# A change to a kernel

A Trainium2 kernel in Tile for eight cores. Each change is traced through the code before it is run; then its result is given, and at the end why.

## The inputs

From the reference program:

~~~python
kernel_name = 'mk_decoder_postln_d1_seqx_r4_5496be'
~~~

The reference program's inputs, by name, type and shape, before any split over the cores:

~~~text
x: bfloat16 [8, 112, 512]
ctx_1024: bfloat16 [8, 375, 256]
L0_attn_wq: bfloat16 [512, 512]
L0_attn_wk: bfloat16 [512, 512]
L0_attn_wv: bfloat16 [512, 512]
L0_attn_wo: bfloat16 [512, 512]
L0_xattn_Wq: bfloat16 [512, 2048]
L0_xattn_Wk: bfloat16 [256, 2048]
L0_xattn_Wv: bfloat16 [256, 2048]
L0_xattn_Wo: bfloat16 [2048, 512]
L0_xattn_gq: bfloat16 [128]
L0_xattn_gk: bfloat16 [128]
L0_ffn_gate_w: bfloat16 [8, 512]
L0_ffn_gate_bias: bfloat16 [8]
L0_ffn_shared_gw: bfloat16 [1408, 512]
L0_ffn_shared_dw: bfloat16 [512, 704]
L0_ffn_up_w: bfloat16 [8, 704, 512]
L0_ffn_down_w: bfloat16 [8, 512, 352]
~~~

## The kernel

This version passes the check below.

~~~python
from contextlib import ExitStack
import concourse.bass as bass
import concourse.tile as tile
from concourse import mybir
from concourse.replica_groups import get_cc_xor_peer_info, get_hbm_peer
F32 = mybir.dt.float32
BF = mybir.dt.bfloat16
U32 = mybir.dt.uint32
ALU = mybir.AluOpType
ACTF = mybir.ActivationFunctionType
AX = mybir.AxisListType
ENG = mybir.EngineType
T = 112
D = 512
H = 16
HD = 32
XD = 128
KV = 375
CD = 256
E_ = 8
EH = 4
HID = 352
HS = 704
KT = [(0, 128), (128, 128), (256, 119)]
NEG = -1.0e30
MESH = ("core_a", "core_b", "hbm")
def input_shard_spec():
    return {
        "x": (MESH, None, None),
        "ctx_1024": (MESH, None, None),
        "L0_ffn_up_w": ("hbm", None, None),
        "L0_ffn_down_w": ("hbm", None, None),
    }
def kernel(tc, ins, outs):
    nc = tc.nc
    ins = {k: v[tuple(slice(None) for _ in v.shape)] for k, v in ins.items()}
    outs = [o[tuple(slice(None) for _ in o.shape)] for o in outs]
    x_d = ins["x"][0]
    ctx_d = ins["ctx_1024"][0]
    out_d = outs[0]
    with (
        tc.sbuf_pool(name="const", bufs=1) as cp,
        tc.sbuf_pool(name="wts", bufs=1) as wp,
        tc.sbuf_pool(name="act", bufs=1) as ap,
        tc.sbuf_pool(name="work", bufs=2) as kp,
        tc.psum_pool(name="ps", bufs=1) as pp,
        tc.manual_schedule(engines={ENG.PE, ENG.Activation, ENG.DVE, ENG.SP}),
        ExitStack() as stack,
    ):
        def bank(tag, bufs):
            def alloc(shape, dt=F32):
                return pp.tile(shape, dt, tag=tag, bufs=bufs, name="ps_" + tag)
            return alloc
        sc, mm, ac, py = bank("sc", 3), bank("mm", 2), bank("ac", 2), bank("py", 1)
        mmul = nc.tensor.matmul
        dve, act = nc.vector, nc.scalar
        act.preload_act_table_set("natural_log_exp_and_others")
        load = nc.sync.dma_start
        x_sb = ap.tile([T, D], BF, name="x_sb")
        load(out=x_sb[:], in_=x_d)
        ctx_sb = ap.tile([128, 3, CD], BF, name="ctx_sb")
        load(out=ctx_sb[:, 0:2, :], in_=ctx_d[0:256, :].rearrange("(t p) c -> p t c", p=128))
        load(out=ctx_sb[0:119, 2, :], in_=ctx_d[256:375, :])
        w_attn = wp.tile([128, 4, 4, D], BF, name="w_attn", tag="w_attn")
        wT = {n: w_attn[:, i] for i, n in enumerate(("wq", "wk", "wv", "wo"))}
        for n in ("wq", "wk", "wv"):
            load(out=wT[n], in_=ins["L0_attn_" + n], transpose=True)
        Wk = wp.tile([128, 2, 2048], BF, name="Wk")
        load(out=Wk[:], in_=ins["L0_xattn_Wk"].rearrange("(c p) n -> p c n", p=128))
        load(out=wT["wo"], in_=ins["L0_attn_wo"], transpose=True)
        Wq = []
        for i in range(2):
            w = wp.tile([128, 4, 1024], BF, name=f"Wq{i}")
            load(out=w[:], in_=ins["L0_xattn_Wq"][:, 1024 * i:1024 * i + 1024].rearrange("(c p) n -> p c n", p=128))
            Wq.append(w)
        Wv = wp.tile([128, 2, 2048], BF, name="Wv")
        load(out=Wv[:], in_=ins["L0_xattn_Wv"].rearrange("(c p) n -> p c n", p=128))
        Wo = wp.tile([128, 16, D], BF, name="Wo")
        load(out=Wo[:], in_=ins["L0_xattn_Wo"].rearrange("(c p) n -> p c n", p=128))
        gwT = wp.tile([128, 4, 2 * HS], BF, name="gwT")
        load(out=gwT[:], in_=ins["L0_ffn_shared_gw"], transpose=True)
        dwT = wp.tile([128, 6, D], BF, name="dwT")
        dw = ins["L0_ffn_shared_dw"]
        load(out=dwT[:, 0:5, :], in_=dw[:, 0:640], transpose=True)
        load(out=dwT[:, 5:6, :], in_=dw[:, 576:704], transpose=True)
        upT = []
        dnT = wp.tile([128, 3, EH * D], BF, name="dnT")
        dsrc = ins["L0_ffn_down_w"].rearrange("e c h -> (e c) h")
        for i in range(2):
            u = wp.tile([128, 4, 2 * HS], BF, name=f"upT{i}", tag="w_attn" if i else "upT0")
            load(out=u[:], in_=ins["L0_ffn_up_w"][2 * i:2 * i + 2].rearrange("e h c -> (e h) c"), transpose=True)
            upT += [u[:, :, 0:HS], u[:, :, HS:2 * HS]]
            if i == 0:
                load(out=dnT[:, 0:2, :], in_=dsrc[:, 0:256], transpose=True)
                load(out=dnT[:, 2:3, :], in_=dsrc[:, 224:352], transpose=True)
        warm = cp.tile([128, 512], BF, name="warm")
        dve.memset(warm[:], 0.0)
        ident = cp.tile([128, 128], BF, name="ident")
        dve.memset(ident[:], 0.0)
        nc.gpsimd.affine_select(
            out=ident[:], in_=ident[:], compare_op=ALU.not_equal, fill=1.0, base=0,
            pattern=[[-1, 128]], channel_multiplier=1,
        )
        mq = cp.tile([T, 4, T], BF, name="mq")
        dve.memset(mq[:], 0.0)
        nc.gpsimd.affine_select(
            out=mq[:], in_=mq[:], compare_op=ALU.is_ge, fill=NEG, base=32,
            pattern=[[0, 4], [-1, T]], channel_multiplier=1,
        )
        mk = cp.tile([T, 4, T], BF, name="mk")
        dve.memset(mk[:], 0.0)
        nc.gpsimd.affine_select(
            out=mk[:], in_=mk[:], compare_op=ALU.is_ge, fill=NEG, base=32,
            pattern=[[0, 4], [1, T]], channel_multiplier=-1,
        )
        eps = cp.tile([128, 2], F32, name="eps")
        dve.memset(eps[:, 0:1], 1e-5)
        dve.memset(eps[:, 1:2], 128e-5)
        ones = cp.tile([128, 128], BF, name="ones")
        dve.memset(ones[:], 1.0)
        nm1 = ap.tile([T, 128], BF, name="nm1")
        dve.memset(nm1[:], 0.0)
        rk = ap.tile([128, 2, 3, 2, 128], BF, name="rk")
        dve.memset(rk[:], 0.0)
        v1 = ap.tile([T, H, HD + 1], BF, name="v1")
        nc.gpsimd.memset(v1[:, :, HD:HD + 1], 1.0)
        gq = cp.tile([128, 1], BF, name="gq")
        gk = cp.tile([128, 1], BF, name="gk")
        nc.gpsimd.dma_start(out=gq[:], in_=ins["L0_xattn_gq"].unsqueeze(1))
        nc.gpsimd.dma_start(out=gk[:], in_=ins["L0_xattn_gk"].unsqueeze(1))
        gate_sb = cp.tile([E_, D], BF, name="gate_sb")
        nc.gpsimd.dma_start(out=gate_sb[:], in_=ins["L0_ffn_gate_w"])
        gbias = cp.tile([T, E_], BF, name="gbias")
        nc.gpsimd.dma_start(out=gbias[:], in_=ins["L0_ffn_gate_bias"].partition_broadcast(T))
        iota8 = cp.tile([T, E_], F32, name="iota8")
        nc.gpsimd.iota(iota8[:], pattern=[[1, E_]], base=0, channel_multiplier=0,
                       allow_small_or_imprecise_dtypes=True)
        g2 = cp.tile([128, 1], F32, name="g2")
        nc.gpsimd.tensor_tensor(out=g2[:], in0=gq[:], in1=gk[:], op=ALU.mult)
        libw = cp.tile([128, 8], BF, name="libw")
        nc.gpsimd.partition_broadcast(libw[:], warm[0:1, 0:8])
        my_e = (dve.partition_id() & 1) * EH
        def keep_warm(p, n):
            for _ in range(n):
                mmul(p[:], warm[:, 0:128], warm[:], start=True, stop=True, skip_group_check=True)
        keep_warm(mm([128, 512]), 8)
        def transposes(p, src, rows, chunks):
            for c in chunks:
                nc.tensor.transpose(p[:, c, :], src[0:rows, c * 128:(c + 1) * 128], ident[0:rows, 0:rows])
        ctxT = ap.tile([128, 2, 384], BF, name="ctxT")
        k2 = ap.tile([128, H, 384], BF, name="k2", tag="k2")
        pss = {}
        def ctx_T(t):
            k0, n = KT[t]
            p = mm([128, 2, 128], BF)
            for c in range(2):
                nc.tensor.transpose(p[:, c, 0:n], ctx_sb[0:n, t, c * 128:(c + 1) * 128], ident[0:n, 0:n])
            dve.tensor_copy(out=ctxT[:, :, k0:k0 + n], in_=p[:, :, 0:n])
        sqs = {}
        def K(*hs):
            for h in hs:
                p = mm([128, KV])
                for c in range(2):
                    mmul(p[:], Wk[:, c, h * 128:(h + 1) * 128], ctxT[:, c, 0:KV], start=(c == 0), stop=(c == 1))
                act.copy(out=k2[:, h, 0:KV], in_=p[:])
        def ksq(*hs):
            for h in hs:
                sqs[h] = kp.tile([128, KV], BF, name="sq", bufs=4)
                dve.tensor_tensor(out=sqs[h][:], in0=k2[:, h, 0:KV], in1=k2[:, h, 0:KV], op=ALU.mult)
        def kss(*hs):
            for h in hs:
                hf, j = divmod(h, 8)
                if j == 0:
                    pss[hf] = sc([128, 3, 8])
                sq = sqs.pop(h)
                for t, (k0, n) in enumerate(KT):
                    mmul(pss[hf][0:n, t, j:j + 1], sq[:, k0:k0 + n], ones[:, 0:1], start=True, stop=True, skip_group_check=True)
        def krsq(hf):
            lr = kp.tile([128, 3, 8], F32, name="lr")
            for t0, t1, n in ((0, 2, 128), (2, 3, 119)):
                act.activation(out=lr[0:n, t0:t1], in_=pss[hf][0:n, t0:t1], func=ACTF.Ln, scale=1.0 / XD, bias=eps[0:n, 0:1])
                act.activation(
                    out=rk[0:n, hf, t0:t1].rearrange("p t s (i z) -> p t s i z", i=4)[:, :, :, :, 0:1],
                    in_=lr[0:n, t0:t1].rearrange("p t (i s z) -> p t s i z", s=2, z=1), func=ACTF.Exp, scale=-0.5)
        rb = {}
        def krT(hf):
            prk = mm([128, 2, 384], BF)
            for s in range(2):
                for t, (k0, n) in enumerate(KT):
                    nc.tensor.transpose(prk[:, s, k0:k0 + n], rk[0:n, hf, t, s, :], ident[0:n, 0:n])
            rkT = kp.tile([128, 2, 384], BF, name="rkT")
            dve.tensor_copy(out=rkT[:, :, 0:KV], in_=prk[:, :, 0:KV])
            for i in range(4):
                r = rb[4 * hf + i] = ap.tile([128, 2, KV], BF, name=f"rb{hf}{i}")
                nc.gpsimd.partition_broadcast(r[:], rkT[32 * i:32 * i + 1, :, 0:KV])
        def ln_stats(r):
            st = kp.tile([T, 6], F32, name="st")
            mv = kp.tile([T, 2], F32, name="mv")
            dve.bn_stats(out=st[:], in_=r[:])
            dve.bn_aggr(out=mv[:], in_=st[:])
            return mv
        def ln_rstd(mv):
            rstd = kp.tile([T, 1], F32, name="rstd")
            act.activation(out=rstd[:], in_=mv[:, 1:2], func=ACTF.Ln, bias=eps[0:T, 0:1])
            act.activation(out=rstd[:], in_=rstd[:], func=ACTF.Exp, scale=-0.5)
            return rstd
        def ln_out(o, r, mv, rstd):
            dve.tensor_scalar(out=o, in0=r[:], scalar1=mv[:, 0:1], scalar2=rstd[:], op0=ALU.subtract, op1=ALU.mult)
        xT = ap.tile([128, 4, T], BF, name="xT")
        p = ac([128, 4, T], BF)
        transposes(p, x_sb, T, range(4))
        dve.tensor_copy(out=xT[:], in_=p[:])
        ctx_T(0)
        ctx_T(1)
        qT = ap.tile([128, 4, T], BF, name="qT")
        kT = ap.tile([128, 4, T], BF, name="kT")
        pq = sc([128, 4, T])
        for m in range(4):
            for c in range(4):
                mmul(pq[:, m, :], wT["wq"][:, c, m * 128:(m + 1) * 128], xT[:, c, :], start=(c == 0), stop=(c == 3))
        dve.tensor_scalar(out=qT[:], in0=pq[:], scalar1=HD ** -0.5, scalar2=None, op0=ALU.mult)
        ctx_T(2)
        keep_warm(mm([128, 512]), 3)
        pk = sc([128, 4, T])
        for m in range(4):
            for c in range(4):
                mmul(pk[:, m, :], wT["wk"][:, c, m * 128:(m + 1) * 128], xT[:, c, :], start=(c == 0), stop=(c == 3))
        act.copy(out=kT[:], in_=pk[:])
        S = [sc([T, 4, T]), sc([T, 4, T]), sc([T, 4, T]), py([T, 4, T])]
        for c in range(4):
            for i in range(4):
                r = slice(32 * i, 32 * i + 32)
                mmul(S[i][:, c, :], qT[r, c, :], kT[r, c, :], start=(c == 0), stop=False, skip_group_check=True)
        for i in range(4):
            mmul(S[i][:, :, 33:T], ident[0:T, 0:T], mq[:, :, 33:T], start=False, stop=True, skip_group_check=True)
            dve.tensor_reduce(out=nm1[:, 4 * i:4 * i + 4], in_=S[i][:], axis=AX.X, op=ALU.max, negate=True)
        pv = ac([T, D])
        for c in range(4):
            mmul(pv[:], xT[:, c, :], wT["wv"][:, c, :], start=(c == 0), stop=(c == 3))
        act.copy(out=v1[:, :, 0:HD], in_=pv[:].rearrange("p (h d) -> p h d", h=H))
        P1 = ap.tile([T, 4, 4, T], BF, name="P1")
        ST = [sc([T, 4, T]), sc([T, 4, T]), sc([T, 4, T]), py([T, 4, T])]
        for i in range(4):
            r = slice(32 * i, 32 * i + 32)
            for c in range(4):
                mmul(ST[i][:, c, :], kT[r, c, :], qT[r, c, :], start=(c == 0), stop=False, skip_group_check=True)
        pnm = ac([128, T], BF)
        nc.tensor.transpose(pnm[:], nm1[:], ident[0:T, 0:T])
        nmT = kp.tile([128, T], BF, name="nmT")
        dve.tensor_copy(out=nmT[:], in_=pnm[:])
        for i in range(4):
            mmul(ST[i][:, :, 0:79], ident[0:T, 0:T], mk[:, :, 0:79], start=False, stop=False, skip_group_check=True)
        for i in range(4):
            for c in range(4):
                mmul(ST[i][:, c, :], ident[:, 4 * i + c:4 * i + c + 1].to_broadcast([128, T]), nmT[:],
                     start=False, stop=True, skip_group_check=True)
            act.activation(out=P1[:, i], in_=ST[i][:], func=ACTF.Exp)
        K(0, 1)
        o1 = ap.tile([T, D], BF, name="o1")
        o1v = o1[:].rearrange("p (h d) -> p h d", h=H)
        o1T = ap.tile([128, 4, T], BF, name="o1T")
        po = [ac([T, 8, HD + 1]), ac([T, 8, HD + 1])]
        for i in range(4):
            for c in range(4):
                h = 4 * c + i
                mmul(po[c // 2][:, h % 8, :], P1[:, i, c, :], v1[:, h, :], start=(i == 0 and c % 2 == 0), stop=(i == 3), skip_group_check=True)
        for half in range(2):
            rs = kp.tile([T, 8, 1], F32, name="rs")
            dve.reciprocal(out=rs[:], in_=po[half][:, :, HD:HD + 1])
            dve.tensor_tensor(out=o1v[:, 8 * half:8 * half + 8, :], in0=po[half][:, :, 0:HD],
                              in1=rs[:].to_broadcast([T, 8, HD]), op=ALU.mult)
        K(2, 3)
        py1 = py([T, D])
        mmul(py1[:], ident[0:T, 0:T], x_sb[:], start=True, stop=False)
        p = ac([128, 4, T], BF)
        transposes(p, o1, T, range(4))
        dve.tensor_copy(out=o1T[:], in_=p[:])
        ksq(0, 1, 2, 3)
        K(4)
        for c in range(4):
            mmul(py1[:], o1T[:, c, :], wT["wo"][:, c, :], start=False, stop=(c == 3))
        mv1 = ln_stats(py1)
        K(5)
        kss(0, 1, 2, 3)
        rstd1 = ln_rstd(mv1)
        ksq(4)
        x1b = ap.tile([T, D], BF, name="x1b")
        ln_out(x1b[:], py1, mv1, rstd1)
        K(6, 7)
        kss(4)
        p = ac([128, 4, T], BF)
        transposes(p, x1b, T, range(4))
        x1T = ap.tile([128, 4, T], BF, name="x1T")
        dve.tensor_copy(out=x1T[:], in_=p[:])
        q2, sqq, pqs, rq, Pn, PT, PC, o2T = {}, {}, {}, {}, {}, {}, {}, {}
        def Qa(g):
            p = pqs[g] = sc([128, 4, T])
            for j in range(4):
                h = (4 * g + j) % 8
                for c in range(4):
                    mmul(p[:, j, :], Wq[g // 2][:, c, h * 128:(h + 1) * 128], x1T[:, c, :], start=(c == 0), stop=(c == 3))
            sqq[g] = kp.tile([128, 4, T], BF, name="sqq")
            act.activation(out=sqq[g][:], in_=p[:], func=ACTF.Square)
            q2[g] = kp.tile([128, 4, T], BF, name="q2", bufs=3)
            dve.tensor_scalar(out=q2[g][:], in0=p[:], scalar1=g2[:], scalar2=None, op0=ALU.mult)
        def Qb(g):
            ps = mm([T, 4])
            for j in range(4):
                mmul(ps[:, j:j + 1], sqq[g][:, j, :], ones[:, 0:1], start=True, stop=True, skip_group_check=True)
            rq[g] = kp.tile([T, 4], F32, name="rq", bufs=3)
            act.activation(out=rq[g][:], in_=ps[:], func=ACTF.Ln, bias=eps[0:T, 1:2])
            act.activation(out=rq[g][:], in_=rq[g][:], func=ACTF.Exp, scale=-0.5)
        smax, ssum = {}, {}
        def Sx(g, jj):
            if jj == 0:
                smax[g] = kp.tile([T, 4], F32, name="smax")
                ssum[g] = kp.tile([T, 4], F32, name="ssum")
                Pn[g] = kp.tile([T, 4, KV], BF, name="Pn")
            js = (2 * jj, 2 * jj + 1)
            sn = {}
            for j in js:
                s = sc([T, KV])
                mmul(s[:], q2[g][:, j, :], k2[:, 4 * g + j, 0:KV], start=True, stop=True)
                sn[j] = kp.tile([T, KV], F32, name="sn", bufs=4)
                dve.tensor_tensor_reduce(out=sn[j][:], in0=s[:], in1=rb[2 * g + jj][0:T, j % 2, :], scale=rq[g][:, j:j + 1],
                                         scalar=-3.0e38, op0=ALU.mult, op1=ALU.max, accum_out=smax[g][:, j:j + 1])
            sl = slice(2 * jj, 2 * jj + 2)
            dve.tensor_scalar(out=smax[g][:, sl], in0=smax[g][:, sl], scalar1=-1.0, scalar2=None, op0=ALU.mult)
            for j in js:
                act.activation(out=Pn[g][:, j, :], in_=sn[j][:], func=ACTF.Exp, bias=smax[g][:, j:j + 1],
                               accum_out=ssum[g][:, j:j + 1])
        def Sn(g, jj):
            sl = slice(2 * jj, 2 * jj + 2)
            dve.reciprocal(out=ssum[g][:, sl], in_=ssum[g][:, sl])
            for j in (2 * jj, 2 * jj + 1):
                dve.tensor_scalar(out=Pn[g][:, j, :], in0=Pn[g][:, j, :], scalar1=ssum[g][:, j:j + 1], scalar2=None, op0=ALU.mult)
        def PTx(g, t):
            k0, n = KT[t]
            if t == 0:
                PT[g] = kp.tile([128, 3, 4, T], BF, name="PT")
            p = mm([128, 4, T], BF)
            for j in range(4):
                nc.tensor.transpose(p[0:n, j, :], Pn[g][:, j, k0:k0 + n], ident[0:T, 0:T])
            (act.copy if t == 1 else dve.tensor_copy)(out=PT[g][0:n, t], in_=p[0:n])
        def PCx(g):
            PC[g] = kp.tile([128, 2, 4, T], BF, name="PC")
            for cc in range(2):
                p = ac([128, 4, T])
                for t, (k0, n) in enumerate(KT):
                    mmul(p[:], ctx_sb[0:n, t, cc * 128:(cc + 1) * 128], PT[g][0:n, t], start=(t == 0), stop=(t == 2))
                (dve.tensor_copy if cc else act.copy)(out=PC[g][:, cc], in_=p[:])
        def Ox(g):
            p = sc([128, 4, T])
            for j in range(4):
                h = 4 * g + j
                for cc in range(2):
                    mmul(p[:, j, :], Wv[:, cc, h * 128:(h + 1) * 128], PC[g][:, cc, j, :], start=(cc == 0), stop=(cc == 1))
            o2T[g] = kp.tile([128, 4, T], BF, name="o2T")
            act.copy(out=o2T[g][:], in_=p[:])
        def Wox(g):
            for j in range(4):
                mmul(py2[:], o2T[g][:, j, :], Wo[:, 4 * g + j, :], start=False, stop=(g == 3 and j == 3))
        Qa(0)
        ksq(5, 6, 7)
        kss(5, 6, 7)
        krsq(0)
        Qb(0)
        krT(0)
        x1 = ap.tile([T, D], F32, name="x1")
        ln_out(x1[:], py1, mv1, rstd1)
        x1lo = ap.tile([T, D], BF, name="x1lo")
        dve.tensor_tensor(out=x1lo[:], in0=x1[:], in1=x1b[:], op=ALU.subtract)
        Qa(1)
        Qb(1)
        K(8, 9)
        ksq(8, 9)
        py2 = py([T, D])
        mmul(py2[:], ident[0:T, 0:T], x1b[:], start=True, stop=False)
        mmul(py2[:], ident[0:T, 0:T], x1lo[:], start=False, stop=False)
        K(10, 11)
        Sx(0, 0)
        ksq(10, 11)
        kss(8, 9)
        K(12, 13)
        Sx(0, 1)
        Sn(0, 0)
        ksq(12, 13)
        kss(10, 11)
        K(14, 15)
        Sn(0, 1)
        ksq(14, 15)
        kss(12, 13)
        for g in range(4):
            PTx(g, 0)
            PTx(g, 1)
            if g == 0:
                kss(14, 15)
                krsq(1)
            if g < 3:
                Sx(g + 1, 0)
            PTx(g, 2)
            if g == 0:
                krT(1)
            if g:
                Ox(g - 1)
            if g < 3:
                Sx(g + 1, 1)
                Sn(g + 1, 0)
            PCx(g)
            if g:
                Wox(g - 1)
            if g < 2:
                Qa(g + 2)
                Qb(g + 2)
            if g < 3:
                Sn(g + 1, 1)
        gateT = cp.tile([128, 4, E_], BF, name="gateT")
        pg = mm([128, 4, E_], BF)
        for c in range(4):
            nc.tensor.transpose(pg[:, c, :], gate_sb[:, c * 128:(c + 1) * 128], ident[0:E_, 0:E_])
        dve.tensor_copy(out=gateT[:], in_=pg[:])
        Ox(3)
        Wox(3)
        mv2 = ln_stats(py2)
        keep_warm(mm([128, 512]), 8)
        rstd2 = ln_rstd(mv2)
        x2b = ap.tile([T, D], BF, name="x2b")
        ln_out(x2b[:], py2, mv2, rstd2)
        act.preload_act_table_set("silu_and_others")
        p = ac([128, 4, T], BF)
        transposes(p, x2b, T, range(4))
        x2T = ap.tile([128, 4, T], BF, name="x2T")
        dve.tensor_copy(out=x2T[:], in_=p[:])
        x2 = ap.tile([T, D], F32, name="x2")
        ln_out(x2[:], py2, mv2, rstd2)
        x2Tn = ap.tile([128, 4, T], BF, name="x2Tn")
        got = ap.tile([T, D], F32, name="got")
        every = ap.tile([T, 7, D], BF, name="every", tag="k2")
        nc.gpsimd.memset(every[:], 0.0)
        exchange = tc.collective(replica_groups=[list(range(8))], shared_outs=[x2Tn[:], got[:], every[:]], sems=3)
        cc = stack.enter_context(exchange)
        def swap(dst, src, recv):
            for arm in tc.SwitchCoreId([ENG.Pool]):
                to = get_hbm_peer(arm.pa)
                cc.remote_dma(dst, src, remote_sem=recv, pid=to.peer_pid,
                              routing_id=to.peer_routing_id, dma_engine_mask=to.peer_dma_mask)
            cc.wait_inc(recv, to.peer_dma_mask.bit_count(), acquire=[dst])
        swap(x2Tn[:], x2T[:], cc.sems[0])
        def router(xt, name):
            plg = ac([T, E_])
            for c in range(4):
                mmul(plg[:], xt[:, c, :], gateT[:, c, :], start=(c == 0), stop=(c == 3))
            sig = kp.tile([T, E_], F32, name="sig")
            act.activation(out=sig[:], in_=plg[:], func=ACTF.Tanh, scale=0.5)
            dve.tensor_scalar(out=sig[:], in0=sig[:], scalar1=0.5, scalar2=0.5, op0=ALU.mult, op1=ALU.add)
            bia = kp.tile([T, E_], F32, name="bia")
            dve.tensor_tensor(out=bia[:], in0=sig[:], in1=gbias[:], op=ALU.add)
            m8 = kp.tile([T, 8], F32, name="m8")
            i8 = kp.tile([T, 8], U32, name="i8")
            f8 = kp.tile([T, 8], F32, name="f8")
            dve.max(out=m8[:], in_=bia[:])
            dve.max_index(out=i8[:], in_max=m8[:], in_values=bia[:])
            dve.tensor_copy(out=f8[:], in_=i8[:])
            we = kp.tile([T, E_], F32, name="we")
            w0 = kp.tile([T, E_], F32, name="w0")
            dve.scalar_tensor_tensor(out=w0[:], in0=iota8[:], scalar=f8[:, 0:1], in1=sig[:], op0=ALU.is_equal, op1=ALU.mult)
            dve.scalar_tensor_tensor(out=we[:], in0=iota8[:], scalar=f8[:, 1:2], in1=sig[:], op0=ALU.is_equal, op1=ALU.mult)
            den = kp.tile([T, 1], F32, name="den")
            dve.tensor_tensor(out=we[:], in0=we[:], in1=w0[:], op=ALU.add)
            dve.tensor_reduce(out=den[:], in_=we[:], axis=AX.X, op=ALU.add)
            dve.reciprocal(out=den[:], in_=den[:])
            mine = ap.tile([T, EH], F32, name=name)
            dve.tensor_scalar(out=mine[:], in0=we[:, bass.ds(my_e, EH)], scalar1=den[:], scalar2=None, op0=ALU.mult)
            return mine
        def glu(w, xt, cg, cu):
            pgt = sc([128, 3, T])
            put = mm([128, 3, T])
            for pt, cs in ((pgt, cg), (put, cu)):
                for k in range(3):
                    for c in range(4):
                        mmul(pt[:, k, :], w[:, c, cs[k]:cs[k] + 128], xt[:, c, :], start=(c == 0), stop=(c == 3))
            sg = kp.tile([128, 3, T], BF, name="sg")
            act.activation(out=sg[:], in_=pgt[:], func=ACTF.Silu)
            h = kp.tile([128, 3, T], BF, name="hT", bufs=3)
            dve.tensor_tensor(out=h[:], in0=put[:], in1=sg[:], op=ALU.mult)
            return h
        hc = [0, 128, 256, 384, 512, 576]
        hk = [128, 128, 128, 128, 64, 128]
        ec = [0, 128, 224]
        ek = [128, 96, 128]
        def glu_s(half):
            return glu(gwT, x2T, [HS + c for c in hc[3 * half:3 * half + 3]], hc[3 * half:3 * half + 3])
        def down_s(pd, half, h):
            for k in range(3):
                i = 3 * half + k
                mmul(pd[:], h[0:hk[i], k, :], dwT[0:hk[i], i, :], start=(i == 0), stop=(i == 5))
        def glu_e(e, xt):
            return glu(upT[e], xt, ec, [HID + c for c in ec])
        def down_e(e, h):
            pd = ac([T, D])
            for k in range(3):
                mmul(pd[:], h[0:ek[k], k, :], dnT[0:ek[k], k, e * D:(e + 1) * D], start=(k == 0), stop=(k == 2))
            return pd
        acc = ap.tile([T, D], F32, name="acc")
        accn = ap.tile([T, D], F32, name="accn")
        h0 = glu_s(0)
        h1 = glu_s(1)
        we = router(x2T, "we")
        pd = py([T, D])
        down_s(pd, 0, h0)
        wen = router(x2Tn, "wen")
        h = glu_e(0, x2Tn)
        down_s(pd, 1, h1)
        dve.tensor_tensor(out=acc[:], in0=pd[:], in1=x2[:], op=ALU.add)
        for n in range(2 * EH):
            e = n % EH
            if n < 2 * EH - 1:
                hn = glu_e((n + 1) % EH, x2Tn if n + 1 < EH else x2T)
            if n == 2 * EH - 2:
                dve.tensor_tensor(out=acc[:], in0=acc[:], in1=got[:], op=ALU.add)
            pd = down_e(e, h)
            h = hn
            if n == 0:
                dve.tensor_scalar(out=accn[:], in0=pd[:], scalar1=wen[:, 0:1], scalar2=None, op0=ALU.mult)
            elif n < EH:
                dve.scalar_tensor_tensor(out=accn[:], in0=pd[:], scalar=wen[:, e:e + 1], in1=accn[:], op0=ALU.mult, op1=ALU.add)
            else:
                dve.scalar_tensor_tensor(out=acc[:], in0=pd[:], scalar=we[:, e:e + 1], in1=acc[:], op0=ALU.mult, op1=ALU.add)
            if n == EH - 1:
                swap(got[:], accn[:], cc.sems[1])
        act.preload_act_table_set("natural_log_exp_and_others")
        y = ap.tile([T, D], BF, name="y")
        mv3 = ln_stats(acc)
        ln_out(y[:], acc, mv3, ln_rstd(mv3))
        load(out=out_d[0], in_=y[:])
        recv = cc.sems[2]
        for arm in tc.SwitchCoreId([ENG.Pool]):
            rank = arm.logical % 8
            if rank:
                to = get_cc_xor_peer_info(arm.logical, rank, node_id_4=arm.node_id_4)
                cc.remote_dma(every[:, rank - 1], y[:], remote_sem=recv, pid=to.peer_pid,
                              routing_id=to.peer_routing_id, dma_engine_mask=to.peer_dma_mask)
            else:
                inc = 0
                for r in range(1, 8):
                    back = get_cc_xor_peer_info(arm.logical + r, r, node_id_4=arm.node_id_4)
                    inc += back.peer_dma_mask.bit_count()
                cc.wait_inc(recv, inc, acquire=[every[:]])
        load(out=out_d[1:8].rearrange("r p f -> p r f"), in_=every[:])
~~~

## The check

Each version is built for the chip and then run in the instruction-level simulator with its race detector on. The run must end, and the outputs must be finite and agree with the reference within bounds. A version can fail by a data race, a semaphore race, a deadlock, NaN or inf, wrong values, a read of memory that it has not written, or a refusal by the build. The simulator fills memory that was never written with NaN and refuses most reads of bytes that still belong to an earlier tile. Tile gives a tile its slot at its first write; tiles of one tag take their slots in the order in which the code first writes them, while other ready work may be reordered; a deadlock over slots is found when the kernel is built.

## Change 1, to the kernel above

~~~diff
--- before.py
+++ after.py
@@ -275,10 +275,11 @@
         p = ac([128, 4, T], BF)
         transposes(p, o1, T, range(4))
         dve.tensor_copy(out=o1T[:], in_=p[:])
-        ksq(0, 1, 2, 3)
+        ksq(0, 1)
         K(4)
         for c in range(4):
             mmul(py1[:], o1T[:, c, :], wT["wo"][:, c, :], start=False, stop=(c == 3))
+        ksq(2, 3)
         mv1 = ln_stats(py1)
         K(5)
         kss(0, 1, 2, 3)
@@ -287,11 +288,16 @@
         x1b = ap.tile([T, D], BF, name="x1b")
         ln_out(x1b[:], py1, mv1, rstd1)
         K(6, 7)
-        kss(4)
+        ksq(5)
         p = ac([128, 4, T], BF)
         transposes(p, x1b, T, range(4))
+        kss(4, 5)
+        ksq(6)
         x1T = ap.tile([128, 4, T], BF, name="x1T")
         dve.tensor_copy(out=x1T[:], in_=p[:])
+        ksq(7)
+        kss(6, 7)
+        krsq(0)
         q2, sqq, pqs, rq, Pn, PT, PC, o2T = {}, {}, {}, {}, {}, {}, {}, {}
         def Qa(g):
             p = pqs[g] = sc([128, 4, T])
@@ -301,21 +307,21 @@
                     mmul(p[:, j, :], Wq[g // 2][:, c, h * 128:(h + 1) * 128], x1T[:, c, :], start=(c == 0), stop=(c == 3))
             sqq[g] = kp.tile([128, 4, T], BF, name="sqq")
             act.activation(out=sqq[g][:], in_=p[:], func=ACTF.Square)
-            q2[g] = kp.tile([128, 4, T], BF, name="q2", bufs=3)
+            q2[g] = kp.tile([128, 4, T], BF, name="q2", bufs=4)
             dve.tensor_scalar(out=q2[g][:], in0=p[:], scalar1=g2[:], scalar2=None, op0=ALU.mult)
         def Qb(g):
             ps = mm([T, 4])
             for j in range(4):
                 mmul(ps[:, j:j + 1], sqq[g][:, j, :], ones[:, 0:1], start=True, stop=True, skip_group_check=True)
-            rq[g] = kp.tile([T, 4], F32, name="rq", bufs=3)
+            rq[g] = kp.tile([T, 4], F32, name="rq", bufs=4)
             act.activation(out=rq[g][:], in_=ps[:], func=ACTF.Ln, bias=eps[0:T, 1:2])
             act.activation(out=rq[g][:], in_=rq[g][:], func=ACTF.Exp, scale=-0.5)
         smax, ssum = {}, {}
         def Sx(g, jj):
             if jj == 0:
-                smax[g] = kp.tile([T, 4], F32, name="smax")
-                ssum[g] = kp.tile([T, 4], F32, name="ssum")
-                Pn[g] = kp.tile([T, 4, KV], BF, name="Pn")
+                smax[g] = kp.tile([T, 4], F32, name="smax", bufs=3)
+                ssum[g] = kp.tile([T, 4], F32, name="ssum", bufs=3)
+                Pn[g] = kp.tile([T, 4, KV], BF, name="Pn", bufs=3)
             js = (2 * jj, 2 * jj + 1)
             sn = {}
             for j in js:
@@ -341,14 +347,14 @@
             p = mm([128, 4, T], BF)
             for j in range(4):
                 nc.tensor.transpose(p[0:n, j, :], Pn[g][:, j, k0:k0 + n], ident[0:T, 0:T])
-            (act.copy if t == 1 else dve.tensor_copy)(out=PT[g][0:n, t], in_=p[0:n])
+            (dve.tensor_copy if t == 2 else act.copy)(out=PT[g][0:n, t], in_=p[0:n])
         def PCx(g):
             PC[g] = kp.tile([128, 2, 4, T], BF, name="PC")
             for cc in range(2):
                 p = ac([128, 4, T])
                 for t, (k0, n) in enumerate(KT):
                     mmul(p[:], ctx_sb[0:n, t, cc * 128:(cc + 1) * 128], PT[g][0:n, t], start=(t == 0), stop=(t == 2))
-                (dve.tensor_copy if cc else act.copy)(out=PC[g][:, cc], in_=p[:])
+                act.copy(out=PC[g][:, cc], in_=p[:])
         def Ox(g):
             p = sc([128, 4, T])
             for j in range(4):
@@ -361,59 +367,62 @@
             for j in range(4):
                 mmul(py2[:], o2T[g][:, j, :], Wo[:, 4 * g + j, :], start=False, stop=(g == 3 and j == 3))
         Qa(0)
-        ksq(5, 6, 7)
-        kss(5, 6, 7)
-        krsq(0)
+        K(8)
+        krT(0)
         Qb(0)
-        krT(0)
+        K(9)
+        Qa(1)
+        ksq(8, 9)
+        K(10)
+        Qb(1)
+        kss(8, 9)
+        K(11)
+        Sx(0, 0)
+        ksq(10, 11)
         x1 = ap.tile([T, D], F32, name="x1")
         ln_out(x1[:], py1, mv1, rstd1)
         x1lo = ap.tile([T, D], BF, name="x1lo")
         dve.tensor_tensor(out=x1lo[:], in0=x1[:], in1=x1b[:], op=ALU.subtract)
-        Qa(1)
-        Qb(1)
-        K(8, 9)
-        ksq(8, 9)
+        Qa(2)
+        K(12)
+        kss(10, 11)
+        Sx(0, 1)
+        Qb(2)
+        K(13)
+        ksq(12, 13)
+        Sn(0, 0)
+        Qa(3)
+        kss(12, 13)
+        Sx(1, 0)
+        Sn(0, 1)
+        K(14, 15)
+        Qb(3)
+        ksq(14, 15)
+        Sx(1, 1)
+        kss(14, 15)
+        krsq(1)
         py2 = py([T, D])
         mmul(py2[:], ident[0:T, 0:T], x1b[:], start=True, stop=False)
         mmul(py2[:], ident[0:T, 0:T], x1lo[:], start=False, stop=False)
-        K(10, 11)
-        Sx(0, 0)
-        ksq(10, 11)
-        kss(8, 9)
-        K(12, 13)
-        Sx(0, 1)
-        Sn(0, 0)
-        ksq(12, 13)
-        kss(10, 11)
-        K(14, 15)
-        Sn(0, 1)
-        ksq(14, 15)
-        kss(12, 13)
         for g in range(4):
-            PTx(g, 0)
-            PTx(g, 1)
-            if g == 0:
-                kss(14, 15)
-                krsq(1)
-            if g < 3:
-                Sx(g + 1, 0)
-            PTx(g, 2)
+            for t in range(3):
+                PTx(g, t)
             if g == 0:
                 krT(1)
+                Sn(1, 0)
+                Sn(1, 1)
+            if g < 2:
+                Sx(g + 2, 0)
             if g:
                 Ox(g - 1)
-            if g < 3:
-                Sx(g + 1, 1)
-                Sn(g + 1, 0)
+            if g < 2:
+                Sx(g + 2, 1)
             PCx(g)
             if g:
                 Wox(g - 1)
             if g < 2:
-                Qa(g + 2)
-                Qb(g + 2)
-            if g < 3:
-                Sn(g + 1, 1)
+                Sn(g + 2, 0)
+                Sn(g + 2, 1)
         gateT = cp.tile([128, 4, E_], BF, name="gateT")
         pg = mm([128, 4, E_], BF)
         for c in range(4):
~~~

### Trace

1. The hunks, in order.
   - `ksq(0,1,2,3)` is split, with `ksq(2,3)` after the wo matmuls (tag `sq`, 4 slots).
   - `ksq(5)`, `kss(4,5)`, `ksq(6)`, `ksq(7)`, `kss(6,7)` and `krsq(0)` move ahead of `Qa(0)` (`sq`, `pss[0]` in `sc`, `rk`, `lr`).
   - `q2` and `rq` go from 3 to 4 slots; `smax`, `ssum` and `Pn` go from 2 to 3.
   - The `PTx` copy moves to ACT for t=0; in `PCx` both copies are on ACT.
   - K, Q, S and `kss` are re-interleaved: all four `Qa` and both `Sx(1,*)` now precede the g loop, and `py2` opens after `krsq(1)`.
   - The g loop runs `Sx(g+2,*)` and `Sn(g+2,*)`, with `Sn(1,*)` in trip 0.

2. Does any `ksq(h)` read `k2[:, h]` before `K(h)` writes it? `K(0,1)`, `K(2,3)`, `K(4)` and `K(5)` come before the `ksq` of those heads, and `K(6,7)` comes before `ksq(5)`, `ksq(6)`, `ksq(7)`. Later: K(8), K(9), then `ksq(8,9)`; K(10), K(11), then `ksq(10,11)`; K(12), K(13), then `ksq(12,13)`; `K(14,15)`, then `ksq(14,15)`. Every head has its writer first.

3. Can the four `sq` slots run out? `ksq(0..3)` fills four and `kss(0..3)` frees them. Then 4 and 5 are live, freed by `kss(4,5)`, and 6 and 7 are freed by `kss(6,7)`. Next, `ksq(8,9)`, `kss(8,9)`, `ksq(10,11)`, `kss(10,11)`, and so on. `ksq(4)` comes after `kss(0,1,2,3)` in the code. At most four are live, and no allocation needs a later release.

4. Are all columns of `pss` written before `krsq`? For hf=0 the calls cover j=0..3, then 4 and 5, then 6 and 7, then `krsq(0)`. For hf=1: 8 and 9 (j=0 allocates the bank), 10 and 11, 12 and 13, 14 and 15, then `krsq(1)`. Each `kss` matmul is a complete group, `start=True, stop=True`. The Trainium skill's PSUM page says `first_mm` clears bits over the bank and leaves data alone, so earlier columns survive. Rows 119..127 of t=2 are not read, as `krsq` uses n=119.

5. `pss[1]` now stays in one of three `sc` banks for far longer: from `kss(8,9)` over `Sx(0,0)`, `Qa(2)`, `Sx(0,1)`, `Qa(3)`, `Sx(1,0)`, `Sx(1,1)` to `krsq(1)`. Does that deadlock? Slots come from a pool of free ones, not a fixed rotation. Two banks remain. In `Sx`, `s` of j is read by its `tensor_tensor_reduce` before the next j is written in code order, so the need is one live `s` plus overlap. In `Qa`, `p` is read by Square and by the `q2` scaling inside the same call. Code order thus never has more than `pss[1]` and one more, and every release needed lies earlier on ACT, DVE and PE. A strict rotation would put `Qa(2)` on the held slot, and its release needs `krsq(1)`, behind `Qa(2)` on PE. That reading conflicts with the free pool, but it is the point with least margin in ordering.

6. The other PSUM tags. `mm` (2 banks): K, Qb, `prk` and PTx tiles are each evacuated within their call. `prk` is 2 x 384 x 2 = 1536 bytes, within a 2048-byte bank. `ac`: the two tiles of PCx are each copied at once. `py`: `py1` is last read by `ln_out(x1[:], py1, ...)`, which precedes `py2`'s first matmul in the code, so the single slot frees. `x1lo` is written before its matmul too.

7. Is `rb` ready for each `Sx`? `krT(0)` gives `rb[0..3]`; `Sx(0,*)` uses 0 and 1, `Sx(1,*)` uses 2 and 3. `krT(1)` in trip 0 gives 4..7 ahead of `Sx(2,0)` in that trip; `Sx(3,*)` runs in trip 1. Keys: `Sx(1,*)` reads heads 4..7, `Sx(2,*)` 8..11 and `Sx(3,*)` 12..15, all written before the loop.

8. Softmax bookkeeping, by trip. `Sn(0,0)` and `Sn(0,1)` follow `Sx(0,0)` and `Sx(0,1)`. Trip 0: `PTx(0,*)`, `krT(1)`, `Sn(1,*)`, `Sx(2,*)`, `PCx(0)`, `Sn(2,*)`. Trip 1: `PTx(1,*)` after `Sn(1,*)`, `Sx(3,*)`, `Ox(0)`, `Wox(0)`, `Sn(3,*)`. Trip 2 runs `PTx(2,*)`, `Ox(1)`, `PCx(2)`, `Wox(1)`; trip 3 the same, one later. Each group is normalised exactly once before it is transposed. The tail keeps `Ox(3)` and `Wox(3)`, whose last matmul has stop.

9. Are three slots of `Pn` enough? Groups 0, 1 and 2 occupy three at trip 0. Group 3 comes in trip 1 after `PTx(0,2)`, the last reader of `Pn[0]`. `smax[3]` and `ssum[3]` follow `Sx(0)` and `Sn(0)`. `q2` and `rq` have a slot per group. `sqq` has two: `Qb(0)` precedes `Qa(2)` and `Qb(1)` precedes `Qa(3)`. `PT`, `PC` and `o2T` are consumed as `Ox(g-1)` precedes `PCx(g)`, one group at a time.

10. Engines: an ACT copy from a bf16 PSUM tile to SBUF for t=0 is what t=1 does; the PSUM page lets ScalarE read any dtype. `act.copy` of fp32 `p` into bf16 `PC` reads PSUM and writes SBUF, also allowed.

11. Space, in bytes per partition rounded to 32. `const`: 4640. `wts`: 16384 + 8192 + 16384 + 8192 + 16384 + 11264 + 6144 + 12288 + 11264 = 106496. `act`: `k2` 12288, eight `rb` of 1504 = 12032, the rest 33760, together 58080. `work`: `sq` 3072, `lr` 192, `rkT` 3072, statistics 192, `nmT` 448, `rs` 64, `sqq` 1792, `q2` 3584, `rq` 128, `smax` and `ssum` 192, `Pn` 9024, `sn` 6016, `PT` 5376, `PC` 3584, `o2T` 1792, router 512, `sg` 1344, `hT` 2016: 42400. The total is 211616. The Trainium skill's SBUF page gives 224 KiB less 16 KiB, about 208 KiB. The margin is about 1,200 bytes: it fits, unless the builder holds back more than a few small constants.

12. Weighing. No read precedes its writer, no tag needs a later release, and values are the same sums in another order of issue. The exchange code and `every` on the `k2` slot come after all `Sx` reads. The riskiest new access is `Qa(2)`'s first write in `sc` while `pss[1]` is held; it closes because `s` of `Sx(0,0)` is read by `tensor_tensor_reduce` earlier, freeing a bank. Next is the SBUF margin of step 11. The forecast is a pass.

Verdict before the run: it passes the check (chance of passing: 77 in 100).

### Result

The version passed the check.

## Why change 1 passed

A near version deadlocked:

~~~text
concourse.bass_interp.DeadlockException: Deadlock detected!
Tile every_1051 (needed by I-1052, InstMemset from kernel.py::449) is waiting for a slot of tag 'k2' of pool 'act' (bufs=1); all of that tag's slots are held by k2_198.
Tile ps_py_742 (needed by I-743, InstMatmult from kernel.py::401) is waiting for a slot of tag 'py' of pool 'ps' (bufs=1); all of that tag's slots are held by ps_py_385.
If the tiles on a line above must be live at the same time, raise bufs= for their tag or give some of them another tag.
Core 0, ins I-746, InstMatmult from kernel.py::349 deadlocked waiting for instruction I-743, InstMatmult from kernel.py::401 to start in instruction I-746
[cut]
~~~

From that version to this one:

~~~diff
--- before.py
+++ after.py
@@ -380,4 +380,8 @@
         Sx(0, 0)
         ksq(10, 11)
+        x1 = ap.tile([T, D], F32, name="x1")
+        ln_out(x1[:], py1, mv1, rstd1)
+        x1lo = ap.tile([T, D], BF, name="x1lo")
+        dve.tensor_tensor(out=x1lo[:], in0=x1[:], in1=x1b[:], op=ALU.subtract)
         Qa(2)
         K(12)
@@ -400,4 +404,5 @@
         py2 = py([T, D])
         mmul(py2[:], ident[0:T, 0:T], x1b[:], start=True, stop=False)
+        mmul(py2[:], ident[0:T, 0:T], x1lo[:], start=False, stop=False)
         for g in range(4):
             for t in range(3):
@@ -419,10 +424,4 @@
                 Sn(g + 2, 0)
                 Sn(g + 2, 1)
-            if g == 2:
-                x1 = ap.tile([T, D], F32, name="x1")
-                ln_out(x1[:], py1, mv1, rstd1)
-                x1lo = ap.tile([T, D], BF, name="x1lo")
-                dve.tensor_tensor(out=x1lo[:], in0=x1[:], in1=x1b[:], op=ALU.subtract)
-                mmul(py2[:], ident[0:T, 0:T], x1lo[:], start=False, stop=False)
         gateT = cp.tile([128, 4, E_], BF, name="gateT")
         pg = mm([128, 4, E_], BF)
~~~

The place that could most easily break is the single `py` bank (`py, 1`). `py2` can be first written only after every access to `py1` has run, and the last of these is the fp32 `ln_out(x1[:], py1, mv1, rstd1)`. Here that line stands after `ksq(10, 11)`, before `mmul(py2[:], ident[0:T, 0:T], x1b[:], start=True, stop=False)`, so the bank is free in code order.

The near version put `ln_out(x1[:], ...)` under `if g == 2:`, after `py2`'s opening matmul and after `Wox(0)` and `Wox(1)`. The message says `ps_py_742` waits for the slot held by `ps_py_385`, and a PE instruction, I-746, waits behind I-743. The release of `py1` needs that late read. It sits on DVE, whose queue is fixed by `tc.manual_schedule`, behind loop work fed by PE, which was stuck at `py2`. The message names the waiting tile and the holder; its cycle is cut, so the DVE link is read from the code: the copy of `PTx(0, 2)` stands before that read on DVE and needs transposes that stand behind `py2`'s opening matmul on PE. `every_1051` waiting on `k2_198` is likely a consequence, since later `Sx` reads of `k2` sit behind the stuck PE.

The other long hold, `pss[1]` in one of three `sc` banks until `krsq(1)`, leaves two banks that `Sx`, `Qa(2)` and `Qa(3)` use and free in turn. The rule on slots comes from the section on the check and from the message.

On a chip. No chip run of this version is shown, and a pass in the simulator leaves that open.

The trace in hindsight. The forecast was right. Step 6 decided it: it names the last read of `py1` and places it before `py2`'s first matmul.

The end of step 9 holds tag by tag: `PCx(g-1)` reads `PT[g-1]` before `PTx(g, t)` writes `PT[g]`, `Ox(g-1)` reads `PC[g-1]` before `PCx(g)` writes `PC[g]`, and `Wox(g-1)` reads `o2T[g-1]` before `Ox(g)` writes `o2T[g]`. Among these three, groups overlap only across different tags.

Step 12 ranked `Qa(2)` in `sc` as the riskiest access; the near version's message points to `py`. Step 5 rested on free-pool allocation, and the pass settles that the `sc` hold does not deadlock in this build. It also settles that the SBUF total of step 11 fits, though not its exact bytes.

To carry over. When matmuls that open a new accumulator are moved in a manually scheduled kernel, check that every reader of the previous tile in that single-slot PSUM tag is traced before the new tile's first write.
